# A change to a kernel

A Trainium2 kernel in raw Bass. Each change is traced through the code before it is run; then its result is given, and at the end why.

## The kernel

This version passes the check below. Parts that the changes do not touch are left out, as marked.

~~~python
from contextlib import ExitStack
import numpy as np
import concourse.bass as bass
from concourse import mybir
F32 = mybir.dt.float32
F32R = mybir.dt.float32r
BF16 = mybir.dt.bfloat16
ALU = mybir.AluOpType
ACT = mybir.ActivationFunctionType
AX = mybir.AxisListType
P = 128
D = 256
# ... lines 13 to 18 left out
NT = T // P
TB = 4
NB = NT // TB
BT = TB * P
EPS = 1e-5
def at_least(eng, sem, value):
    if isinstance(value, int) and value <= 0:
# ... lines 26 to 29 left out
def skewed(eng, body, n, first=1, last=1):
# ... lines 31 to 39 left out
def live(idx, total):
    return not isinstance(idx, int) or 0 <= idx < total
# ... lines 42 to 47 left out
def at_third(idx):
    return isinstance(idx, int) and idx == 3
def last_block(b):
    return isinstance(b, int) and b == NB
def final_block(b):
    return isinstance(b, int) and b == NB - 1
def after_last(b):
    return isinstance(b, int) and b > NB
def at_start(idx):
    return isinstance(idx, int) and idx == 0
def ffn(nc, name, X, ident, lane, *, up, down, norm=None, hidden_bias=None, out_bias=None,
# ... lines 59 to 61 left out
    R = 4
    with ExitStack() as c:
# ... lines 64 to 145 left out
        N = NB // 2
# ... lines 147 to 159 left out
        def second(g):
            if first_after_begun(g):
                return 6
            return 4 if window is not None and isinstance(g, int) and g == NB + 1 else at_second
        def first_at(g):
            return 3 if first_after_begun(g) else at_first
        def first_after_begun(g):
            return begun and isinstance(g, int) and g == 3
        def closing(g):
            return (out_dram is not None or window is not None) and isinstance(g, int) and g == NB + 2
# ... lines 170 to 173 left out
        def rows(b, t=0, n=1):
            if window is not None and last_block(b):
                return X[:, bass.ds(t // 2 + NT // 2 * (t % 2), n), :]
            return X[:, bass.ds(TB * (b - NB) + t if last_block(b) or after_last(b) else TB * b + t, n), :]
        def fresh(b):
            return live(b, TOTAL) and not (ready and at_start(b)) and not done(b - 1)
        def done(b):
            return begun and isinstance(b, int) and b == 0
        def to_do(b):
            return live(b, NB) and not done(b)
        def unmeasured(b):
            return live(b, MEASURED) and not (isinstance(b, int) and b < KNOWN)
        @block.sync
        def _(sp):
            prefetch(sp, loads, prefetched)
            if first_input is not None:
# ... lines 190 to 199 left out
                with sp.Fori(1, N) as i:
                    body(i)
            if out_dram is not None:
# ... lines 203 to 209 left out
                with sp.Fori(1, N - 1) as i:
# ... lines 211 to 220 left out
                sp.wait_ge(stored[0], 16 * N)
                sp.wait_ge(stored[1], 16 * (N - 1))
# ... lines 223 to 227 left out
        def _(pool):
# ... lines 229 to 273 left out
            def work_before(b):
                return 5 * b if ternary else NB + 5 * (b - NB) if after_last(b) else b
            def scales(b, k):
                if ternary or next_norm == "ternary" and (last_block(b) or after_last(b)):
# ... lines 278 to 351 left out
            def body(i):
                for k in range(2):
                    g = 2 * i + k
                    b = g - 2
                    if not ternary:
                        if unmeasured(g) and not first_after_begun(g):
                            scales(g, k)
                        if begun and isinstance(g, int) and g == 2:
# ... lines 360 to 386 left out
            skewed(pool, body, N, first=3 if begun else 2, last=2)
        @block.vector
        def _(dve):
            def statistics(b, t):
                if t == 0:
                    at_least(dve, mv_done, b)
                    if window is not None and last_block(b):
                        dve.wait_ge(y_done, YD * (NB // 2 + 1))
                nc.vector.bn_stats(stats[:, t, :], rows(b, t).rearrange("p o d -> p (o d)")).then_inc(stats_done, 1)
            def aggregate(b, k):
                at_least(dve, xn_done, b - 1)
                at_least(dve, scale_done, b - 1)
                dve.wait_ge(stats_done, TB * (b + 1))
                apart(dve, dve_waited)
                for t in range(TB):
                    last = nc.vector.bn_aggr(mv[:, k, t, :], stats[:, t, :])
                last.then_inc(mv_done, 1)
# ... lines 404 to 421 left out
            def input_low(b, j, k):
                dve.wait_ge(xt_read, KD * b + j + 1)
                full = tp[j][:, :] if ternary else xt[:, j, :]
                nc.vector.tensor_tensor(xt_lo[:, k, j, :], full, xt_hi[:, k, j, :].bitcast(F32),
                                        ALU.subtract).then_inc(xt_ready, 1)
# ... lines 427 to 559 left out
            def body(i):
                for k in range(2):
                    g = 2 * i + k
                    b = g - 2
                    for m in range(MF):
                        if m == 0 and not ternary and fresh(g - 1) and not first_after_begun(g):
# ... lines 566 to 572 left out
                        if m == 0 and ternary and fresh(g - 1):
                            normalise(g - 1, 1 - k)
                        if m == first_at(g) and fresh(g - 1):
                            input_low(g - 1, 0, 1 - k)
                        if m == second(g) and fresh(g - 1):
                            input_low(g - 1, 1, 1 - k)
                        if 1 <= m < 3 and unmeasured(g):
                            statistics(g, 2 * m - 2)
                            statistics(g, 2 * m - 1)
                            if m == 2:
                                aggregate(g, k)
# ... lines 584 to 587 left out
                        if isinstance(g, int):
# ... lines 589 to 597 left out
            skewed(dve, body, N, first=3 if begun else 2, last=2)
        @block.scalar
        def _(act):
# ... lines 601 to 664 left out
            def body(i):
                for k in range(2):
                    g = 2 * i + k
                    b = g - 2
                    for m in range(MF):
                        if to_do(b):
                            hidden(b, m)
                        if m == first_at(g) and fresh(g - 1):
                            inputs(g - 1, 0, 1 - k)
                        if m == second(g) and fresh(g - 1):
# ... lines 675 to 679 left out
                        if isinstance(g, int):
# ... lines 681 to 687 left out
            skewed(act, body, N, first=3 if begun else 2, last=2)
        @block.tensor
        def _(pe):
# ... lines 691 to 727 left out
            def square_sums(b, half):
                if half == 1 and final_block(b):
                    pe.wait_ge(sq_added, 4 * b + (2 if adds_late(b) else 3))
                    pe.wait_ge(act_sq, ACT_SQ * (b + 1))
                    pe.wait_ge(pool_sq, POOL_SQ * (b + 1))
                    pieces = (4, 5, 6, 7) if adds_late(b) else (4, 6, 7)
                else:
                    pe.wait_ge(sq_added, 4 * b + 2 * (half + 1))
                    pieces = (4 * half, 4 * half + 2)
                if half == 0:
                    at_least(pe, ms_done, b)
                    if at_start(b):
                        pe.wait_ge(powers_set, 4)
                for m in pieces:
                    for t in range(TB):
                        last = nc.tensor.matmul(sqp[SEG * t:SEG * (t + 1), 0:P], ones[:, :], h_sq[:, m, t * P:(t + 1) * P],
                                                start=(half == 0 and m == 0), stop=(half == 1 and m == pieces[-1]))
                last.then_inc(sums_full if half else sq_used, 1)
            def last_down(m):
                if m == 0:
                    down_product(NB - 1, MF - 2, 1, between=lambda: square_sums(NB - 1, 1))
# ... lines 749 to 779 left out
            def body(i):
                for k in range(2):
                    g = 2 * i + k
                    b = g - 2
                    for m in range(MF):
# ... lines 785 to 789 left out
                        if m == 0 and isinstance(g, int) and g == 1 + BEGUN:
                            made_before()
                        if ternary and m == (1 if last_block(b) else 3) and live(b - 1, NB):
                            square_sums(b - 1, 1)
                        if m == first_at(g) and fresh(g - 1):
                            transposes(g - 1, 0)
                        if m == second(g) and fresh(g - 1):
# ... lines 797 to 799 left out
                        if ternary and m == 7 and live(b, NB):
                            square_sums(b, 0)
# ... lines 802 to 807 left out
                        if isinstance(g, int) and at_third(step_of(g)) and m == 2 and make_ternary:
                            weight_total(g)
            skewed(pe, body, N, first=3 if begun else 2, last=2)
# ... lines 811 to 839 left out
def retention(nc, name, X, ident, lane, *, qkv, gate, out_w, norm, gn, rotary, decay, group_eps, carry, state_decay,
              causal, next_up, next_down, next_bias, scratch, loads=(), halves=(), next_norm=None, first=None):
    with ExitStack() as c:
# ... lines 843 to 876 left out
        R = 4
# ... lines 878 to 934 left out
        U = 2 * TB
        N = NT // U
        NH = NT // 2
        AHEAD = 2 * TB
# ... lines 939 to 942 left out
        def rows(i, at, t, n=1):
            if last_block(2 * i + at) or after_last(2 * i + at):
                return X[:, bass.ds(TB * (2 * i + at - NB) + t, n), :]
            return X[:, bass.ds(TB * (i + at // 2 + CPB * (at % 2)) + t, n), :]
        def fresh(b):
            return live(b, TOTAL) and not (first is None and at_start(b))
# ... lines 949 to 968 left out
        def _(pool):
# ... lines 970 to 1049 left out
            def body(i):
                for k in range(U):
                    n = U * i + k - AHEAD
                    if live(n, NT):
                        rotary_sum(n, k)
                    if k % TB == TB - 1 and fresh(2 * i + k // TB):
                        if not at_start(i):
                            scales(2 * i + k // TB, k // TB)
                        elif k == TB - 1:
# ... lines 1059 to 1064 left out
                    if isinstance(i, int) and i == N and k == U - 1:
                        second_scale()
                    at = (k - AHEAD - 4) // 2
                    if k % 2 == 0 and live(4 * i + at, NH):
                        group_rstd(4 * i + at, at)
                    at = (k - AHEAD - 5) // 2
                    if k % 2 == 1 and live(4 * i + at, NH):
                        gated(4 * i + at, at)
            skewed(pool, body, N, first=2, last=2)
        @block.vector
        def _(dve):
# ... lines 1076 to 1085 left out
            def own_low(j):
                dve.wait_ge(own_hi_done, j + 1)
                low_half(nc, first["halves"][j]).then_inc(own_lo_done, 1)
            def x_wait(b, at, t):
                if at_start(b):
                    dve.wait_ge(tile_loaded[t], 16)
                elif isinstance(b, int):
# ... lines 1093 to 1097 left out
            def statistics(b, i, at, t):
                if t == 0:
                    at_least(dve, mv_done, b)
                if first is not None and not last_block(b) and not after_last(b) and (t == 0 or at_start(b)):
                    x_wait(b, at, t)
                nc.vector.bn_stats(stats[:, t, :], rows(i, at, t).rearrange("p o d -> p (o d)")
                                   ).then_inc(stats_done, 1)
            def aggregate(b, at):
                at_least(dve, xn_done, b - 1)
                dve.wait_ge(stats_done, TB * (b + 1))
                apart(dve, dve_waited)
                for t in range(TB):
                    last = nc.vector.bn_aggr(mv[:, at % 2, t, :], stats[:, t, :])
                last.then_inc(mv_done, 1)
            def input_low(b, j, at):
                dve.wait_ge(xt_read, KD * b + j + 1)
                par = at % 2
                nc.vector.tensor_tensor(xt_lo[:, par, j, :], xt[:, j, :], xt_hi[:, par, j, :].bitcast(F32),
                                        ALU.subtract).then_inc(xt_ready, 1)
# ... lines 1117 to 1146 left out
            def next_state(n, at):
                t, par = at % TB, at // TB % 2
                dve.wait_ge(kv_full, n + 1)
                at_least(dve, state_done, n if t else n - TB)
                nc.vector.tensor_tensor(state_in[:, :, :], kv[:, 0:NG * HD].rearrange("p (j e) -> p j e", j=NG),
                                        own_state[:, par, :, :], ALU.add).then_inc(in_done, 1)
                dve.wait_ge(in_done, n + 1)
                nc.vector.tensor_tensor(own_state[:, par, :, :], state_in[:, :, :],
                                        carry[:, :].unsqueeze(2).to_broadcast([P, NG, HD]), ALU.mult)
                nc.vector.tensor_tensor(state[:, par, (t + 1) % 2, :, :].rearrange("p j (h e) -> p j h e", h=HG),
                                        state_in[:, :, :].unsqueeze(2).to_broadcast([P, NG, HG, HD]),
                                        state_decay[:, :, :].rearrange("p j (h e) -> p j h e", h=HG), ALU.mult
                                        ).then_inc(state_done, 1)
            def square_sums(q):
                dve.wait_ge(sq_done, q + 1)
                at_least(dve, rstd_done, q)
                nc.vector.tensor_reduce(sums[:, 0, :], y_sq[:, :, :].rearrange("p t (h d) -> p (t h) d", h=H),
                                        axis=AX.X, op=ALU.add).then_inc(sq_sum_done, 1)
                dve.wait_ge(sq_sum_done, q + 1)
                nc.vector.tensor_tensor(sums[:, 1, :].rearrange("p (t h) -> p t h", t=2),
                                        sums[:, 0, :].rearrange("p (t h) -> p t h", t=2),
                                        group_eps[:, :].unsqueeze(1).to_broadcast([P, 2, H]), ALU.add
                                        ).then_inc(var_done, 1)
            def gated_low(q):
                dve.wait_ge(gy_hi_done, q + 1)
                nc.vector.tensor_tensor(gy_lo[:, :, :], yt[:, :, :], gy_hi[:, :, :].bitcast(F32), ALU.subtract
                                        ).then_inc(gy_ready, 1)
            def residual(q, i, at):
                dve.wait_ge(wo_full, q + 1)
                if first is not None and at % 2 == 0:
                    dve.wait_ge(x_done, 2 * i + at // 2 + 1)
                x_rows = rows(i, at // 2, 2 * (at % 2), 2)
                nc.vector.tensor_tensor(x_rows, pj[1][:, :].rearrange("p (t d) -> p t d", t=2), x_rows, ALU.add
                                        ).then_inc(wo_done, 1)
            def first_normalise(b):
                dve.wait_ge(first_scaled, b + 1)
                if b == 1:
                    dve.wait_ge(tp_full, KD)
                for t in range(TB):
                    last = nc.vector.tensor_scalar(xn[:, t, :], X[:, CPB * TB * b + t, :], mv[:, b, t, 0:1],
                                                   scale[:, b, 0, 0, t:t + 1],
                                                   ALU.subtract, ALU.mult)
                last.then_inc(xn_done, 1)
            def next_normalise():
                dve.wait_ge(next_scaled, 1)
                dve.wait_ge(tp_full, KD * (NB + 1))
                for t in range(TB):
                    last = nc.vector.tensor_scalar(xn[:, t, :], X[:, TB + t, :], mv[:, 1, t, 0:1],
                                                   next_scale[:, 1, t:t + 1], ALU.subtract, ALU.mult)
                last.then_inc(next_xn_done, 1)
            def next_input_low(j):
                dve.wait_ge(next_xt_read, j + 1)
                nc.vector.tensor_tensor(xt_lo[:, 1, j, :], xt[:, j, :], xt_hi[:, 1, j, :].bitcast(F32), ALU.subtract)
            def hidden_low(m):
                dve.wait_ge(h_read, m + 1)
                at_least(dve, h_used, m - R + 1)
                nc.vector.tensor_tensor(h_lo[:, m % R, :], h[:, m % R, :], h_hi[:, m % R, :].bitcast(F32), ALU.subtract
                                        ).then_inc(h_ready, 1)
            def next_residual():
                for s in range(2):
                    dve.wait_ge(next_y_full, s + 1)
                    two = X[:, 2 * s:2 * s + 2, :]
                    nc.vector.tensor_tensor(two, next_y[s].rearrange("p (t d) -> p t d", t=2), two, ALU.add)
            def drain(i):
                next_state(NT - 2, NT - 2)
                masked(NT - 1, NT - 1)
                square_sums(NH - 2)
                gated_low(NH - 3)
                hidden_low(0)
                next_normalise()
                residual(NH - 3, i, NH - 3 - 4 * i)
                hidden_low(1)
                square_sums(NH - 1)
                hidden_low(2)
                gated_low(NH - 2)
                hidden_low(3)
                residual(NH - 2, i, NH - 2 - 4 * i)
                gated_low(NH - 1)
                hidden_low(4)
                hidden_low(5)
                residual(NH - 1, i, NH - 1 - 4 * i)
                next_input_low(0)
                next_input_low(1)
                hidden_low(6)
                hidden_low(7)
                next_residual()
            def body(i):
                if isinstance(i, int) and i == N + 1:
                    drain(i)
                    return
                for k in range(U):
                    n = U * i + k - AHEAD
                    if first is not None and at_start(n):
# ... lines 1240 to 1245 stand in the diff
                        masked(n - 1, k - 1)
                    if live(n, NT):
                        values(n, k)
                    if at_start(n):
                        for t in range(TB):
                            statistics(1, 0, 1, t)
                        aggregate(1, 1)
                    if at_start(n - 1):
                        first_normalise(1)
                    if at_start(n - 2):
# ... lines 1256 to 1288 stand in the diff
                            for j in range(2):
                                own_low(j)
                            centre_values()
                        dve.wait_ge(consts_set, 3)
                    if isinstance(i, int) and i == 1 and k >= U // 2:
                        for j in range(2 * k - U, 2 * k - U + 2):
                            dve.wait_ge(hi_done, j + 1)
                            low_half(nc, halves[j])
            if first is None:
                dve.sem_inc(xt_ready, KD)
                dve.sem_inc(stats_done, TB)
                dve.sem_inc(mv_done, 1)
            skewed(dve, body, N, first=2, last=2)
        @block.scalar
        def _(act):
            def normalise(b, i, at):
                act.wait_ge(scale_done, b + 1)
                at_least(act, tp_full, KD * b)
                for t in range(TB):
                    last = nc.scalar.activation(xn[:, t, :], rows(i, at, t).rearrange("p o d -> p (o d)"),
                                                ACT.Identity, bias=scale[:, at % 2, 1, 0, t:t + 1],
                                                scale=scale[:, at % 2, 0, 0, t:t + 1])
                last.then_inc(xn_done, 1)
            def rows_in_place(b, i, at):
                for t in range(TB):
                    row = rows(i, at, t).rearrange("p o d -> p (o d)")
                    last = nc.scalar.activation(row, row, ACT.Identity, bias=scale[:, at % 2, 1, 1, t:t + 1],
                                                scale=scale[:, at % 2, 0, 1, t:t + 1])
                last.then_inc(x_done, 1)
            def own_high(j):
                high_half(nc, first["halves"][j]).then_inc(own_hi_done, 1)
            def inputs(b, j, at):
                act.wait_ge(tp_full, KD * b + j + 1)
                at_least(act, xt_ready, KD * (b - 1) + j + 1)
                at_least(act, v_full, TB * (b - 1))
                par = at % 2
                ln = next_norm if last_block(b) else norm
                for out in (xt[:, j, :], xt_hi[:, par, j, :]):
                    last = nc.scalar.activation(out, transposed(b, j)[:, :], ACT.Identity,
                                                bias=ln[:, 1, j:j + 1], scale=ln[:, 0, j:j + 1])
                last.then_inc(xt_read, 1)
            def heads_out(n, at):
                act.wait_ge(tq_full, n + 1)
                at_least(act, y_full, n - 1)
                nc.scalar.activation(qkt[:, at % 2, :, :, :].rearrange("p a j n -> p (a j n)"), tr[0][:, :], ACT.Copy
                                     ).then_inc(tq_done, 1)
            def gates(b, m, at):
                act.wait_ge(g_full, KD * b + m + 1)
                at_least(act, gy_done, 2 * (b - 1))
                nc.scalar.activation(gt[:, at % 2, m, :], pj[1][:, :], ACT.Silu).then_inc(g_done, 1)
            def columns_out(n, at):
                act.wait_ge(y_full, n + 1)
                at_least(act, back_full, n - 1)
                nc.scalar.activation(y_cols[:, at % 2, :, :].rearrange("p j n -> p (j n)"), yp, ACT.Copy
                                     ).then_inc(y_moved, 1)
            def rows_out(n, q, at):
                act.wait_ge(back_full, n + 1)
                if at % 2 == 0:
                    at_least(act, yt_full, q - 1)
                nc.scalar.activation(y[:, at // 2 % 2, at % 2, :], back, ACT.Copy).then_inc(y_done, 1)
            def squares(q, at):
                act.wait_ge(y_done, 2 * q + 2)
                at_least(act, sq_sum_done, q)
                nc.scalar.activation(y_sq[:, :, :], y[:, at % 2, :, :], ACT.Square, scale=HD ** -0.5
                                     ).then_inc(sq_done, 1)
            def normed(q):
                act.wait_ge(yt_full, q + 1)
                at_least(act, gy_ready, q)
                for j in range(KD):
                    last = nc.scalar.activation(yt[:, j, :], tr[1][:, HT * j:HT * (j + 1)], ACT.Identity,
                                                bias=gn[:, 1, j:j + 1], scale=gn[:, 0, j:j + 1])
                last.then_inc(yt_read, 1)
            def gated_high(q):
                act.wait_ge(gy_done, q + 1)
                at_least(act, wo_full, q)
                nc.scalar.activation(gy_hi[:, :, :], yt[:, :, :], ACT.Copy).then_inc(gy_hi_done, 1)
            def hidden(m):
                act.wait_ge(h_full, m + 1)
                at_least(act, h_ready, m - R + 1)
                at_least(act, h_used, m - R + 1)
# ... lines 1369 to 1402 left out
            def body(i):
                if isinstance(i, int) and i == N + 1:
                    drain()
                    return
                for k in range(U):
                    n, t = U * i + k - AHEAD, k % TB
                    b, at = 2 * i + (k - AHEAD) // TB, (k - AHEAD) // TB
                    if at_start(n - 2):
                        inputs(1, 0, 1)
                    q = 4 * i + (k - AHEAD - 3) // 2
                    if live(n - 3, NT):
                        rows_out(n - 3, q, k - AHEAD - 3)
                    if t % 2 == 0:
                        half = (k - AHEAD - 4) // 2
                        if live(4 * i + half, NH):
                            squares(4 * i + half, half)
                        half = (k - AHEAD - 6) // 2
                        if live(4 * i + half, NH):
                            gated_high(4 * i + half)
                        ahead = t == 0 and fresh(b + 1) and not at_start(b) and not at_start(b + 1)
# ... lines 1423 to 1433 left out
                    else:
                        if first is not None and at_start(i) and k == TB + 1:
                            act.wait_ge(early_loaded, 16 * len(first["early"]))
                        if fresh(b + 1) and not at_start(n - 1):
# ... lines 1438 to 1440 left out
                        if first is not None and at_start(i) and k == U - 1:
# ... lines 1442 to 1445 left out
                        half = (k - AHEAD - 5) // 2
# ... lines 1447 to 1454 left out
                    if at_start(i) and k == U - 1 and first is not None:
# ... lines 1456 to 1461 left out
                    if isinstance(i, int) and i == 1 and k >= U // 2:
                        if k == U // 2:
                            act.wait_ge(prefetched, 16 * len(loads))
                        for j in range(2 * k - U, 2 * k - U + 2):
                            high_half(nc, halves[j]).then_inc(hi_done, 1)
            if first is not None:
                prefetch(act, first["early"], early_loaded)
# ... lines 1469 to 1473 left out
            skewed(act, body, N, first=2, last=2)
        @block.tensor
        def _(pe):
# ... lines 1477 to 1511 left out
            def transposes(b, j, m):
# ... lines 1513 to 1516 left out
                elif not (first is not None and at_start(b)):
# ... lines 1518 to 1603 left out
            if first is not None:
                pe.wait_ge(early_loaded, 16 * len(first["early"]))
            def up_product(m):
# ... lines 1607 to 1609 left out
                elif m == 1:
# ... lines 1611 to 1664 left out
            def body(i):
                if isinstance(i, int) and i == N + 1:
                    drain()
                    return
                for k in range(U):
                    n, t = U * i + k - AHEAD, k % TB
                    b, at = 2 * i + (k - AHEAD) // TB, (k - AHEAD) // TB
                    if live(n, NT):
                        project_heads(n, b, k - AHEAD)
# ... lines 1674 to 1677 left out
                    if live(n - 2, NT):
                        chunk_out(n - 2, k - AHEAD - 2)
                    if live(n, NT):
                        project_values(n, k - AHEAD)
                    if t % 2 == 0:
                        if live(n, NT):
                            gate_product(b, t // 2, 4 * i + (k - AHEAD) // 2, at)
                        if fresh(b + 1) and not at_start(n):
                            transposes(b + 1, t // 2, 4 * i + (k - AHEAD) // 2 + 2)
                    else:
                        half = (k - AHEAD - 7) // 2
                        if live(4 * i + half, NH):
                            out_product(4 * i + half)
                        half = (k - AHEAD - 5) // 2
# ... lines 1692 to 1699 left out
            skewed(pe, body, N, first=2, last=2)
# ... lines 1701 to 1715 left out
    own, before = np.where(m <= n, 0.0, MASKED), np.where(m > n, 0.0, MASKED)
# ... lines 1717 to 1722 left out
def window_attention(nc, name, X, ident, lane, *, qkv, out_w, gain, win_rotary, masks, ident_b, ident_r, minus_half,
                     padded, kt, v_odd, v_even, raw, sq, sq_sum, rms, rot):
    R = 4
    with ExitStack() as c:
# ... lines 1727 to 1730 left out
        NH = WH + WKV
# ... lines 1732 to 1800 left out
        U = R
        N = NT // U
# ... lines 1803 to 1805 left out
        def fresh(n):
            return live(n, NT) and not (isinstance(n, int) and n < TB)
        def made(n, tiles):
            return isinstance(n, int) and n < tiles
        def head_sums(n):
            return third_sums if early(n - 1) else sq_sum
        def early(n):
            return isinstance(n, int) and n == 1
        def final_tile(n):
            return isinstance(n, int) and n == NT - 1
# ... lines 1816 to 1825 left out
        def row(i, k, lag):
            at = k - lag
            return bass.ds((U // 2) * i + at // 2 + (NT // 2) * (at % 2), 1)
        @block.gpsimd
        def _(pool):
# ... lines 1831 to 1895 left out
            def body(i):
                for k in range(U):
                    n = U * i + k
# ... lines 1899 to 1906 left out
                    if early(n - 2):
                        begin()
                    if fresh(n):
                        norm_scale(n, k)
                    if isinstance(n, int) and n == NT + 2:
                        next_scales()
            skewed(pool, body, N, first=2, last=2)
        @block.vector
        def _(dve):
# ... lines 1916 to 1925 left out
            def next_statistics(tiles):
                for t in tiles:
                    nc.vector.bn_stats(next_stats[:, t, :], X[:, t, :]).then_inc(next_stats_done, 1)
# ... lines 1929 to 1944 left out
            def statistics(n, i, k):
                at_least(dve, scale_done, n - 1)
                nc.vector.bn_stats(stats[:, k % 2, :], X[:, row(i, k, 0), :].rearrange("p o d -> p (o d)")
                                   ).then_inc(stats_done, 1)
            def aggregate(n, k):
                dve.wait_ge(stats_done, n + 1)
                apart(dve, dve_waited)
                nc.vector.bn_aggr(mv[:, k % 2, :], stats[:, k % 2, :]).then_inc(mv_done, 1)
# ... lines 1953 to 1959 left out
            def input_low(n, k):
                dve.wait_ge(xt_hi_done, n + 1)
                nc.vector.tensor_tensor(lane_lo[:, 0, :, slot(k)], tr[:, 0:D].rearrange("p (j t) -> p j t", j=KD),
                                        lane_hi[:, 0, :, slot(k)].bitcast(F32), ALU.subtract).then_inc(xt_ready, 1)
            def rotate(n, i, k, lag):
# ... lines 1965 to 1968 left out
                tab = win_rotary[:, bass.ds((U // 2) * i + at // 2, 1), :, :].rearrange(
# ... lines 1970 to 1978 left out
            def square_sums(n):
                dve.wait_ge(sq_done, n + 1)
                if not early(n - 1):
                    at_least(dve, rms_work, n)
                nc.vector.tensor_reduce(head_sums(n)[:, :], sq[:, :, :],
                                        axis=AX.X, op=ALU.add).then_inc(sq_sum_done, 1)
# ... lines 1985 to 2031 left out
            def body(i):
                for k in range(U):
                    n = U * i + k
                    if fresh(n - 2):
                        input_low(n - 2, k - 2)
# ... lines 2037 to 2040 left out
                    if isinstance(n, int) and n == NT + 5:
# ... lines 2042 to 2046 left out
                    if fresh(n - 1):
# ... lines 2048 to 2052 left out
                    if isinstance(n, int) and n == NT + 2:
                        next_statistics(range(2, 4))
                    if live(n - 2, NT) and not made(n - 2, 3):
                        square_sums(n - 2)
                        raw_out(n - 2, k - 2)
                    if early(n - 2):
# ... lines 2059 to 2061 left out
                        square_sums(2)
                    if fresh(n) and not at_start(n - 4):
                        statistics(n, i, k)
                    if live(n - 4, NT) and not final_tile(n - 4):
                        probs_copy(n - 4, 0)
                    if at_start(n - 4):
                        statistics(n, i, k)
                    if live(n - 2, NT) and not made(n - 2, 2):
                        rotate(n - 2, i, k, 2)
                    if fresh(n):
                        aggregate(n, k)
# ... lines 2073 to 2075 left out
                    if isinstance(n, int) and n == NT + 5:
# ... lines 2077 to 2081 left out
                    if isinstance(n, int) and n == NT + 1:
                        next_statistics(range(0, 2))
                    if isinstance(n, int) and n == NT + 2:
                        next_statistics(range(4, 2 * TB))
                        next_aggregate()
                    if isinstance(n, int) and n == NT + 3:
                        next_normalise()
            skewed(dve, body, N, first=2, last=2)
        @block.scalar
        def _(act):
# ... lines 2092 to 2147 left out
            def body(i):
                for k in range(U):
                    n = U * i + k
                    if fresh(n - 2):
# ... lines 2152 to 2169 left out
                    if early(n - 2):
# ... lines 2171 to 2182 left out
                    if isinstance(n, int) and n == NT + 4:
# ... lines 2184 to 2187 left out
            skewed(act, body, N, first=2, last=2)
        @block.tensor
        def _(pe):
# ... lines 2191 to 2244 left out
            def masked(n):
                first = isinstance(n, int) and n < B
# ... lines 2247 to 2316 left out
            def body(i):
                for k in range(U):
                    n = U * i + k
# ... lines 2320 to 2339 left out
                    if isinstance(n, int) and n == 3:
# ... lines 2341 to 2349 left out
                    if early(n - 2):
# ... lines 2351 to 2368 left out
                    if fresh(n - 1):
# ... lines 2370 to 2374 left out
            skewed(pe, body, N, first=2, last=2)
def hybrid_block(nc, d, out):
    x_blocks = d["x"].rearrange("(b q) d -> b q d", q=BT)
    out_blocks = out.rearrange("(b q) d -> b q d", q=BT)
    with ExitStack() as ctx:
# ... lines 2380 to 2408 left out
        win_stage, at = {}, 0
# ... lines 2410 to 2419 left out
        with ExitStack() as c:
# ... lines 2421 to 2437 left out
            early = [(whole(kept[n]), d[n]) for n in ("ident", "ln1")]
# ... lines 2439 to 2445 left out
            for layer in range(L):
                last = layer == L - 1
                with nc.cleanup_on_exit():
                    retention(nc, f"ret{layer}", X, ident, lane, qkv=qkv, gate=gate, out_w=out_w,
# ... lines 2450 to 2452 left out
                              first=None if layer else dict(x=d["x"], early=early, weights=ret_stages[0], tables=tables,
# ... lines 2454 to 2465 left out
        NH = WH + WKV
# ... lines 2467 to 2524 left out
~~~

## The check

Each version is built for the chip and then run in the instruction-level simulator with its race detector on. The run must end, and the outputs must be finite and agree with the reference within bounds. A version can fail by a data race, a semaphore race, a deadlock, NaN or inf, wrong values, a read of memory that it has not written, or a refusal by the build. The simulator fills memory that was never written with NaN and refuses most reads of bytes that still belong to an earlier tile.

## Change 1, to the kernel above

~~~diff
--- before.py
+++ after.py
@@ -1240,6 +1240,30 @@
                         dve.wait_ge(rotary_loaded, 16 * 2)
                     if live(n, NT):
                         rotate(n, i, k - AHEAD)
+                    if k % 2 == 0:
+                        at = (k - AHEAD - 4) // 2
+                        if live(4 * i + at, NH):
+                            square_sums(4 * i + at)
+                        at = (k - AHEAD - 6) // 2
+                        if live(4 * i + at, NH):
+                            gated_low(4 * i + at)
+                    else:
+                        at = (k - AHEAD) // TB + 1
+                        if fresh(2 * i + at) and not at_start(n - 1):
+                            input_low(2 * i + at, k % TB // 2, at)
+                        if first is not None and at_start(i) and k == U - 1:
+                            own_low(2)
+                            own_low(3)
+                    if at_start(i) and k >= TB:
+                        pass
+                    elif fresh(2 * i + k // TB) or (after_last(2 * i + k // TB) and i == N):
+                        if k % TB < TB - 1:
+                            statistics(2 * i + k // TB, i, k // TB, k % TB)
+                        if k % TB == TB - 2:
+                            statistics(2 * i + k // TB, i, k // TB, TB - 1)
+                            aggregate(2 * i + k // TB, k // TB)
+                    if live(n - 2, NT):
+                        next_state(n - 2, k - 2)
                     if first is not None and at_start(n - 1):
                         dve.wait_ge(tables_loaded, 16 * (len(first["tables"]) - 2))
                     if live(n - 1, NT):
@@ -1256,33 +1280,10 @@
                         input_low(1, 0, 1)
                         if first is not None:
                             own_low(4)
-                    if k % 2 == 0:
-                        at = (k - AHEAD - 4) // 2
-                        if live(4 * i + at, NH):
-                            square_sums(4 * i + at)
-                        at = (k - AHEAD - 6) // 2
-                        if live(4 * i + at, NH):
-                            gated_low(4 * i + at)
-                    else:
-                        at = (k - AHEAD) // TB + 1
-                        if fresh(2 * i + at) and not at_start(n - 1):
-                            input_low(2 * i + at, k % TB // 2, at)
-                        if first is not None and at_start(i) and k == U - 1:
-                            own_low(2)
-                            own_low(3)
+                    if k % 2 == 1:
                         at = (k - AHEAD - 7) // 2
                         if live(4 * i + at, NH):
                             residual(4 * i + at, i, at)
-                    if live(n - 2, NT):
-                        next_state(n - 2, k - 2)
-                    if at_start(i) and k >= TB:
-                        pass
-                    elif fresh(2 * i + k // TB) or (after_last(2 * i + k // TB) and i == N):
-                        if k % TB < TB - 1:
-                            statistics(2 * i + k // TB, i, k // TB, k % TB)
-                        if k % TB == TB - 2:
-                            statistics(2 * i + k // TB, i, k // TB, TB - 1)
-                            aggregate(2 * i + k // TB, k // TB)
                     if at_start(i) and k == TB - 2:
                         if first is not None:
                             first_normalise(0)
~~~

### Trace

1. The diff, in order.
 - Hunk 1, vector queue of `retention`, inserted after `rotate(n, ...)` and before `masked(n - 1, ...)`. It adds `square_sums` (`y_sq`, `sums`), `gated_low` (`gy_lo`), `input_low` (`xt_lo`), `own_low(2)` and `own_low(3)`. It also adds `statistics`/`aggregate` (`stats`, `mv`, `stats_done`, `mv_done`) and `next_state(n - 2, ...)` (`state_in`, `own_state`, `state`).
 - Hunk 2 removes the same calls from after `values`, the `at_start(n)` statistics of block 1, `first_normalise(1)` and the `at_start(n - 2)` work. `residual` stays there under `if k % 2 == 1`.
 No shape, bank or allocation changes; only issue order on one queue.

2. Trip i = 0. `U = 2 * TB` = 8 and `AHEAD` = 8, so n = k - 8 is negative and no tile is live. With `first` given, k = 0, 1, 2 issue `statistics(0, 0, 0, t)` and k = 2 adds t = 3 and `aggregate(0, 0)`. `mv_done` becomes 1, `stats_done` becomes 4. `first_normalise(0)` still follows at k = 2. At k = 5 and 7, `input_low(0, j, 0)` runs, and k = 7 adds `own_low(2)`, `own_low(3)`. The blocks jumped over are all inactive here, so this trip keeps its order.

3. Layers with `first` None: `fresh(0)` is false, and the prologue does `dve.sem_inc(stats_done, TB)` and `dve.sem_inc(mv_done, 1)`. The state after i = 0 is again `mv_done` = 1, `stats_done` = 4.

4. Trip i = 1, k = 0. Here n = 0, so `at_start(n)` holds. `first=2` in `skewed` is consistent with Python integers for i = 0 and 1, and the passing code relies on `at_start(n)` firing for block 1. The moved code runs first. `at_start(i)` is false, and `fresh(2 * i + k // TB)` is `fresh(2)`, true. As k % TB = 0, `statistics(2, 1, 0, 0)` is issued. Its first line, for t == 0, is `at_least(dve, mv_done, b)` with b = 2.

5. Who brings `mv_done` to 2? The printed incrementer is `last.then_inc(mv_done, 1)` in `aggregate`. Block 1's call is `aggregate(1, 1)` under `if at_start(n):`, at this same i = 1, k = 0. Before the change it stood ahead of the statistics branch, so the wait found 2. Now it stands behind. `at_least` skips values at or below 0; 2 is not skipped. Could block 1 have been aggregated in trip 0? For k = 4 to 7 the branch is `if at_start(i) and k >= TB: pass`, so no. Each engine runs its own instruction stream, so the vector queue stops at this wait and never issues the aggregate that would satisfy it.

6. Does another wait trip earlier? At i = 1, k = 0 the moved even branch has at = (0 - 8 - 4) // 2 = -6, q = -2, not live; `gated_low` has at = -7, q = -3, not live. `rotate(0, 1, -8)` is unchanged. Nothing new precedes the block 2 statistics.

7. `next_state`, middle trip i = 2, k = 4: n = 12, so `next_state(10, 2)` waits for `kv_full` 11. Would that need `masked(11)` or `values(12)`, now later in the queue? The tensor engine calls `chunk_out(n - 2)` before `project_values(n)`, but the inner waits are left out. State reuse keeps its own `kv_full`, `in_done` and `state_done` waits. The printed lines show no cycle here.

8. Last trip i = N: `statistics(2N + 1, ...)` at k = 4 to 6 reads X tiles 4 to 7. The late `residual` at k = 5 handles q = 4N - 5. Tiles 4 to 7 belong to q = 4 and 5; q = 5 is issued at trip 3, k = 1. Whether that matters for this N depends on an omitted constant, but moving statistics within k = 4 or 6 passes no odd-k residual.

9. Forecast: the vector queue should block in the first retention layer at i = 1, k = 0, on `mv_done >= 2` with the value at 1. The blocked instruction sits ahead of its own producer, so every schedule meets it. The pool, scalar and tensor queues then starve behind it. No numerical or race fault is visible before that point.

Verdict before the run: it deadlocks (chance of passing: 2 in 100).

### Result

The version deadlocked.

~~~text
DeadlockException: Deadlock detected!
simulate(): machine quiescent with 41 timeline(s) still parked — deadlock:
  core 0 I-103: parked on SemWait { wait: SyncWait { sync_type: semaphore, id: 139, ant_name: Some("ret0_mv_done"), wait_mode: sem_ge_imm, wait_value: Some(2), wait_reg: None }, receive_overhead_ns: 8 }
  core 0 I-1419: parked on SemWait { wait: SyncWait { sync_type: semaphore, id: 154, ant_name: Some("ret0_tq_full"), wait_mode: sem_ge_imm, wait_value: Some(2), wait_reg: None }, receive_overhead_ns: 8 }
  core 0 I-2129: parked on SemWait { wait: SyncWait { sync_type: semaphore, id: 151, ant_name: Some("ret0_v_done"), wait_mode: sem_ge_imm, wait_value: Some(1), wait_reg: None }, receive_overhead_ns: 29 }
[cut]
~~~

## Trying a fix

Step 5 found this fault. I-103 is parked on `ret0_mv_done` >= 2, the count that the wait in `statistics(2, 1, 0, 0)` also needs. Its only source, `aggregate(1, 1)`, now stands behind that `statistics` wait in the vector queue. Block 1's statistics and aggregate must precede the hoisted statistics branch.

~~~diff
--- before.py
+++ after.py
@@ -1255,4 +1255,8 @@
                             own_low(2)
                             own_low(3)
+                    if at_start(n):
+                        for t in range(TB):
+                            statistics(1, 0, 1, t)
+                        aggregate(1, 1)
                     if at_start(i) and k >= TB:
                         pass
@@ -1271,8 +1275,4 @@
                     if live(n, NT):
                         values(n, k)
-                    if at_start(n):
-                        for t in range(TB):
-                            statistics(1, 0, 1, t)
-                        aggregate(1, 1)
                     if at_start(n - 1):
                         first_normalise(1)
~~~

At i = 1, k = 0 block 1 now finds `mv_done` at 1 and raises it to 2, and `stats_done` reaches 8 before block 2 starts. Counts and buffers stay the same. The remaining risk is a second fault hidden by the first: `next_state` and `input_low` still run before `masked` and `values`, and some tensor and scalar waits are left out. The printed waits show no cycle, so passing is more likely. Chance of passing: 77 in 100.

The patched version passed the check.

The pass confirms that putting `aggregate(1, 1)` ahead of block 2's statistics ends the deadlock, and that the moved `next_state` and `input_low` do not fail in the simulator; the patched version was not run on a chip. The patch cures the fault, adds no wait and keeps every hoisted call. It gives up only the old place of block 1's statistics, which now come before `values(0, 0)`. No other printed place needs mending.

## Why change 1 failed

A wait can be met only by an increment that does not stand behind it on the same queue. Before the change, the order of the two calls protected these lines: block 1's aggregate came ahead of block 2's statistics.

The rule comes from the code, with the Trainium skill's architecture page: each engine has its own instruction stream and synchronises only through semaphores. VectorE's queue is strict FIFO by its TensorE and PSUM pages, so a chip would hang as well (not run).

The trace in hindsight. The forecast was right, and step 5 decided it. The message bears out steps 4 and 9. Step 7 left the moved `next_state` open because the inner tensor waits are not printed, and step 8 left the last trip open because N is not printed. The patched version keeps `next_state` and the statistics in their moved places for every trip, so in the simulator neither place fails; that says nothing about a chip.

To carry over. When a steady-state block moves earlier on one engine's queue, run the first live trip, and check that no semaphore value it waits for depends on a call that now stands behind the wait on the same queue, whether directly or through another engine. Include one-off start-up calls such as those under `at_start(n)`.
